# A change to a kernel

A Trainium2 kernel in raw Bass. Each change is traced through the code before it is run; then its result is given, and at the end why.

## The inputs

From the reference program:

~~~python
kernel_name = 'mk_seq_postln_d1_jaxref_r4_eec7fc'
_drawn_inputs = setup_inputs
def setup_inputs(seed: int=0):
    np.random.seed(seed)
    _w = jnp.asarray
    def _L0_attn_setup():
        import jax, jax.numpy as jnp
        import numpy as np
        B, T, C = (2, 512, 256)
        N_HEAD = 16
        HEAD_DIM = C // N_HEAD
        ATTN_MODE = 'local'
        LOCAL_ATTN_CTX = 64
        def build_mask(n, attn_mode, local_attn_ctx):
            i = jnp.arange(n)[:, None]
            j = jnp.arange(n)[None, :]
            causal = j <= i
            if attn_mode == 'all':
                return causal
            if attn_mode == 'local':
                return causal & (j >= i - local_attn_ctx)
            if attn_mode == 'strided':
                return causal & (j % local_attn_ctx == 0)
            raise ValueError(attn_mode)
        key = jax.random.key(seed)
        k1, k2, k3 = jax.random.split(key, 3)
        s = 0.02
        return {'x': jax.random.normal(k1, (B, T, C), dtype=jnp.float32), 'W_attn': jax.random.normal(k2, (C, 3 * C), dtype=jnp.float32) * s, 'b_attn': jnp.zeros((3 * C,), dtype=jnp.float32), 'W_proj': jax.random.normal(k3, (C, C), dtype=jnp.float32) * s, 'b_proj': jnp.zeros((C,), dtype=jnp.float32)}
    _L0_attn_in = _L0_attn_setup()
    def _L0_ffn_setup():
        import jax, jax.numpy as jnp
        import numpy as np
        LN_EPS = 1e-12
        key = jax.random.key(seed)
        ks = jax.random.split(key, 8)
        B, S, H, I, E = (4, 512, 256, 1024, 8)
        sH = 1.0 / np.sqrt(H)
        sI = 1.0 / np.sqrt(I)
        return {'hidden_states': jax.random.normal(ks[0], (B, S, H), dtype=jnp.float32), 'Wr': jax.random.uniform(ks[1], (E, H), jnp.float32, -sH, sH), 'W1': jax.random.uniform(ks[2], (E, H, I), jnp.float32, -sH, sH), 'b1': jax.random.uniform(ks[3], (E, I), jnp.float32, -sH, sH), 'Wo': jax.random.uniform(ks[4], (I, H), jnp.float32, -sI, sI), 'bo': jax.random.uniform(ks[5], (H,), jnp.float32, -sI, sI), 'gamma': jnp.ones((H,), jnp.float32), 'beta': jnp.zeros((H,), jnp.float32)}
    _L0_ffn_in = _L0_ffn_setup()
    _d = {'L0_attn_x': _L0_attn_in['x'], 'L0_attn_W_attn': _L0_attn_in['W_attn'], 'L0_attn_b_attn': _L0_attn_in['b_attn'], 'L0_attn_W_proj': _L0_attn_in['W_proj'], 'L0_attn_b_proj': _L0_attn_in['b_proj'], 'L0_ffn_Wr': _L0_ffn_in['Wr'], 'L0_ffn_W1': _L0_ffn_in['W1'], 'L0_ffn_b1': _L0_ffn_in['b1'], 'L0_ffn_Wo': _L0_ffn_in['Wo'], 'L0_ffn_bo': _L0_ffn_in['bo'], 'L0_ffn_gamma': _L0_ffn_in['gamma'], 'L0_ffn_beta': _L0_ffn_in['beta']}
    _x0 = _d['L0_attn_x']
    _d['L0_attn_x'] = jax.random.normal(jax.random.fold_in(jax.random.key(seed), 1), (2, 2048, 256), dtype=_x0.dtype)
    del _x0
    return _d
def setup_inputs(seed=0):
    import zlib
    import numpy as np
    out = dict(_drawn_inputs(seed))
    spreads = {'L0_attn_b_attn': (0.0, 0.1),
     'L0_attn_b_proj': (0.0, 0.1),
     'L0_ffn_gamma': (1.0, 0.2),
     'L0_ffn_beta': (0.0, 0.1)}
    factors = {'L0_attn_W_attn': 3.177, 'L0_ffn_b1': 8.0, 'L0_ffn_bo': 5.907}
    for name, (base, spread) in spreads.items():
        noise = np.random.default_rng([zlib.crc32(name.encode()), seed]).standard_normal(out[name].shape)
        drawn = base * np.exp(spread * noise) if base else spread * noise
        out[name] = jnp.asarray(drawn.astype(out[name].dtype))
    for name, factor in factors.items():
        out[name] = (out[name] * factor).astype(out[name].dtype)
    return out
~~~

## The kernel

This version passes the check below. Parts that the changes do not touch are left out, as marked.

~~~python
import concourse.bass as bass
from concourse import mybir
from contextlib import ExitStack
def attention_then_routed_ffn(
    nc: bass.Bass,
    x: bass.AP,
    w_attn: bass.AP,
    b_attn: bass.AP,
    w_proj: bass.AP,
    b_proj: bass.AP,
    w_router: bass.AP,
    w1: bass.AP,
# ... lines 13 to 18 left out
):
    f32, f16, bf16 = mybir.dt.float32, mybir.dt.float16, mybir.dt.bfloat16
    i32, u32 = mybir.dt.int32, mybir.dt.uint32
    ALU = mybir.AluOpType
    ACT = mybir.ActivationFunctionType
    AX = mybir.AxisListType
    P = 128
    B, T, C = x.shape
    E, _, I = w1.shape
    N = B * T
    HEADS = 16
    HD = C // HEADS
    BLK = 64
    SCALE = float(HD) ** -0.5
    TILES = N // P
    SEQ = T // P
    CC = C // P
    CH = HEADS // CC
    PAIRS = CH // 2
# ... lines 38 to 44 stand in the diff
    MASKED = -1e30
    ROW = C + 1
    NO_TOKEN = 1 << 20
    UNITS = E * CC
    assert UNITS * 2 == TILES and TILES % 2 == 0 and SLOT_TILES % 2 == 1
    x_rows = x.rearrange("b (t p) c -> (b t) p c", p=P)
# ... lines 51 to 57 stand in the diff
    ctx = ExitStack()
    with ctx:
        def sb(name, shape, dt):
            return ctx.enter_context(nc.sbuf_tensor(name, shape, dt))
        def sem(name):
            return ctx.enter_context(nc.semaphore(name))
# ... lines 64 to 67 left out
        wa = [sb(f"wa_{s}", [P, CC, 3 * C], f16) for s in ("hi", "lo")]
        wp = [sb(f"wp_{s}", [P, CC, C], f16) for s in ("hi", "lo")]
        wo = [sb(f"wo_{s}", [P, IC, C], f16) for s in ("hi", "lo")]
        w1s = [sb(f"w1_{s}", [P, UNITS, I], f16) for s in ("hi", "lo")]
# ... lines 72 to 83 left out
        ident = sb("ident", [P, P], f32)
# ... lines 85 to 88 left out
        before = sb("before", [P, P], bf16)
        ones_b = sb("ones_b", [P, P], bf16)
        fill = sb("fill", [P, ROW], f32)
        power, zero, eps_outer, eps_ffn = (sb(n, [P, 1], f32) for n in ("power", "zero", "eps_outer", "eps_ffn"))
        xin = [sb(f"xin{k}", [P, C], f32) for k in range(2)]
        xres = [sb(f"xres{k}", [P, C], f32) for k in range(2)]
        xT = [sb(f"xT_{s}", [P, CC, P], f16) for s in ("hi", "lo")]
# ... lines 96 to 102 left out
        probs = [sb(f"probs{u}", [P, PAIRS, P], f32) for u in range(UNITS_T)]
        rden = sb("rden", [P, CC, 2 * PAIRS], f32)
        att = sb("att", [P, 2, CC, PAIRS, HD], f32)
        attT = [sb(f"attT_{s}", [P, 2, 2, BLK], f16) for s in ("hi", "lo")]
        y = sb("y", [P, C], f32)
        stats = sb("stats", [P, 6], f32)
# ... lines 109 to 154 stand in the diff
        stats_a = sb("stats_a", [P, 6], f32)
# ... lines 156 to 160 left out
        rs_a = sb("rs_a", [P, 1], f32)
# ... lines 162 to 167 stand in the diff
        ps_s = [ps[:, 2 + k, :] for k in range(2)]
        ps_t = [ps[:, 4 + k, :] for k in range(2)]
        ps_o = ps[:, 6:6 + CC, 0:2 * PAIRS * 2 * (HD + 1)].rearrange("p c (n o) -> p c n o", o=2 * (HD + 1))
        ps_h = [ps[:, 2 * k:2 * k + 2, :] for k in range(2)]
        ps_y = [ps[:, 4 + k, 0:C] for k in range(2)]
        ps_sx = [ps[:, 6 + k, 0:CC * P].rearrange("p (k t) -> p k t", k=CC) for k in range(2)]
# ... lines 174 to 180 stand in the diff
        setupT_done, setupT_out = sem("setupT_done"), sem("setupT_out")
        xT_done, xh_done, xl_done = sem("xT_done"), sem("xh_done"), sem("xl_done")
        qk_done, qkh_done, qkl_done = sem("qk_done"), sem("qkh_done"), sem("qkl_done")
        kcar_done = sem("kcar_done")
        v_done, v_out, vlow_done, vhigh_done = sem("v_done"), sem("v_out"), sem("vlow_done"), sem("vhigh_done")
        s_done, mx_done, diag_done, st_done = sem("s_done"), sem("mx_done"), sem("diag_done"), sem("st_done")
        exp_done, pv_done = sem("exp_done"), sem("pv_done")
        rden_done, att_done, attT_done = sem("rden_done"), sem("att_done"), sem("attT_done")
# ... lines 189 to 199 stand in the diff
        sT_done, sh_done, sl_done = sem("sT_done"), sem("sh_done"), sem("sl_done")
        h_done, g_done, hh_done, hl_done = sem("h_done"), sem("g_done"), sem("hh_done"), sem("hl_done")
        ffn_done, y2_done, bna_done, mva_done = sem("ffn_done"), sem("y2_done"), sem("bna_done"), sem("mva_done")
# ... lines 203 to 206 left out
        out_st = [sem(f"out_st{k}") for k in range(2)]
        ATTN_LOADS, FFN_LOADS = 6, 6
        N_CONSTS = 1
        def apart(eng):
            eng.wait_ge(attn_w_ld, 16 * ATTN_LOADS)
        def variant(t):
            if isinstance(t, int):
# ... lines 214 to 228 stand in the diff
            body(0, 0, 0, True, True, True, False)
            body(1, 1, 0, True, True, True, True)
# ... lines 231 to 234 left out
            last = SLOT_TILES - 1
# ... lines 236 to 240 left out
        def _(sp):
# ... lines 242 to 245 left out
            sp.dma_start(bv[:, :], b_attn[2 * C:3 * C].unsqueeze(0).broadcast_to([P, C])).then_inc(attn_w_ld, 16)
            for o in range(2):
                sp.dma_start(wp_in[:, o, :], w_proj.rearrange("(n o d) c -> o n d c", o=2, d=HD)[o])\
# ... lines 249 to 256 stand in the diff
                    sp.dma_start(xin[p][:, :], x_rows[t + 2]).then_inc(xin_ld[p], 16)
                wait(sp, y_done, t - 1)
                sp.dma_start(xres[p][:, :], x_rows[t]).then_inc(xres_ld[p], 16)
                if p == 0:
                    wait(sp, w1l_done, 2 * hf)
                    sp.dma_start(w1_in[:, :], w1_units[hf]).then_inc(w1_ld, 16)
            for t in range(3):
                body(t, t % 2, t // 2)
            with sp.Fori(0, (TILES - 6) // 2) as i:
                body(2 * i + 3, 1, i + 1)
# ... lines 267 to 288 stand in the diff
                loads(2 * i + 3, 1, i + 1)
# ... lines 290 to 295 left out
        def _(pool):
            step = [0]
            def link(ins):
                step[0] += 1
                ins.then_inc(consts_step, 1)
                pool.wait_ge(consts_step, step[0])
            link(nc.gpsimd.memset(ident[:, :], 0.0))
            link(nc.gpsimd.affine_select(out=ident[:, :], in_=ident[:, :], compare_op=ALU.not_equal, fill=1.0,
# ... lines 304 to 310 stand in the diff
            link(nc.gpsimd.affine_select(out=band[:, :], in_=band[:, :], compare_op=ALU.is_ge, fill=0.0,
                                         base=HD - 1, pattern=[[HD, CH]], channel_multiplier=-1))
# ... lines 313 to 315 left out
            for e in range(2):
                r = slice(BLK * e, BLK * e + BLK)
                for sign, base in ((1, 0), (-1, BLK)):
                    link(nc.gpsimd.affine_select(
                        out=mask_q[r, :, :], in_=mask_q[r, :, :], compare_op=ALU.is_ge, fill=MASKED,
                        base=base, pattern=[[0, 2], [sign, P]], channel_multiplier=-sign))
# ... lines 322 to 326 left out
            nc.gpsimd.memset(k_[0][:, :, :, 0:BLK], 0.0)
# ... lines 328 to 346 stand in the diff
                    nc.gpsimd.tensor_tensor(k_[1 - p][:, :, :, 0:BLK], k_[p][:, :, :, P:P + BLK],
                                            zero[:, :].unsqueeze(2).unsqueeze(3).broadcast_to([P, 2, CC, BLK]),
                                            ALU.add)\
                        .then_inc(kcar_done, 1)
                def diagonals(u):
                    pool.wait_ge(mx_done, 4 * t + u + 1)
                    wait(pool, st_done, 4 * t + u - 1)
                    nc.gpsimd.tensor_tensor(
                        diag[u % 2][:, :, :], ident_b[:, :].unsqueeze(1).broadcast_to([P, PAIRS, P]),
                        mx[u % 2][:, :].unsqueeze(2).broadcast_to([P, PAIRS, P]), ALU.mult).then_inc(diag_done, 1)
                if cur:
                    diagonals(0)
                if prv:
                    pool.wait_ge(xres_ld[1 - p], 16 * (hf + p))
                    nc.gpsimd.tensor_tensor(xres[1 - p][:, :], xres[1 - p][:, :], bp[:, :], ALU.add)\
                        .then_inc(xrb_done, 1)
                if cur:
                    diagonals(1)
                    diagonals(2)
                if prv:
                    pool.wait_ge(mv_done, t)
                    wait(pool, x1_done, t - 1)
                    nc.gpsimd.tensor_tensor(veps[:, :], meanvar[:, 1:2], eps_outer[:, :], ALU.add)\
                        .then_inc(veps_done, 1)
                    pool.wait_ge(veps_done, t)
# ... lines 372 to 390 stand in the diff
                    pool.wait_ge(mva_done, j)
# ... lines 392 to 403 left out
                if norm:
# ... lines 405 to 409 left out
                    nc.gpsimd.tensor_tensor(rs_b[:, :], ve_b[:, :], power[:, :], ALU.pow)\
                        .then_inc(rsb_done, 1)
# ... lines 412 to 421 stand in the diff
        @block.scalar
        def _(act):
# ... lines 424 to 433 left out
            nc.scalar.activation(wp[0][:, :, :], wp_in[:, :, :], ACT.Copy, scale=W_UP).then_inc(whi_done, 1)
            act.wait_ge(ffn_w_ld, 16 * FFN_LOADS)
            nc.scalar.activation(wo[0][:, :, :], wo_in[:, :, :], ACT.Copy, scale=W_UP).then_inc(whi_done, 1)
# ... lines 437 to 443 stand in the diff
                    nc.scalar.activation(xT[0][:, :, :], ps_x, ACT.Copy).then_inc(xh_done, 1)
                if prv:
# ... lines 446 to 479 left out
                if prv:
                    act.wait_ge(x1T_done, t)
# ... lines 482 to 488 stand in the diff
                    act.wait_ge(sT_done, j + 3)
                    wait(act, h_done, 2 * j + 2)
                    nc.scalar.activation(sT[p][0][:, :, :], ps_sx[p], ACT.Copy).then_inc(sh_done, 1)
# ... lines 492 to 510 left out
        def _(dve):
# ... lines 512 to 519 left out
            nc.vector.scalar_tensor_tensor(wp[1][:, :, :], wp_in[:, :, :], W_UP, wp[0][:, :, :],
                                           ALU.mult, ALU.subtract).then_inc(wlo_done, 1)
# ... lines 522 to 528 stand in the diff
                    nc.vector.tensor_reduce(mx[u % 2][:, :], ps_s[u % 2].rearrange("p (a k) -> p a k", k=P),
                                            AX.X, ALU.max).then_inc(mx_done, 1)
                def spread(s):
                    for n in range(CH):
                        last = nc.vector.tensor_scalar(
# ... lines 534 to 536 left out
                if prv:
# ... lines 538 to 545 left out
                    for e in range(2):
                        r, own = slice(BLK * e, BLK * e + BLK), e * (HD + 1)
                        for c in range(CC):
                            last = nc.vector.tensor_tensor(
                                att[r, :, c, :, :].rearrange("p b a d -> p b a d"),
                                ps_o[r, c, :, own:own + HD].rearrange("p (b a) d -> p b a d", b=2),
# ... lines 552 to 566 stand in the diff
                    nc.vector.tensor_tensor(attT[1][:, :, :, :], ps_aT, attT[0][:, :, :, :], ALU.subtract)\
                        .then_inc(al_done, 1)
# ... lines 569 to 584 left out
                if prv:
                    dve.wait_ge(proj_done, t)
                    dve.wait_ge(xrb_done, t)
                    wait(dve, x1_done, t - 1)
                    nc.vector.scalar_tensor_tensor(y[:, :], ps_m[:, 0:C], W_DOWN, xres[1 - p][:, :],
                                                   ALU.mult, ALU.add).then_inc(y_done, 1)
                if cur:
                    maxima(2)
                if prv:
                    dve.wait_ge(y_done, t)
                    nc.vector.bn_stats(stats[:, :], y[:, :]).then_inc(bn_done, 1)
                    apart(dve)
                    dve.wait_ge(bn_done, t)
                    wait(dve, rstd_done, t - 1)
                    nc.vector.bn_aggr(meanvar[:, :], stats[:, :]).then_inc(mv_done, 1)
                if cur:
                    maxima(3)
                if nxt:
# ... lines 603 to 611 stand in the diff
                    spread(1).then_inc(qbd_done, 1)
# ... lines 613 to 615 left out
                    wait(dve, vhigh_done, t)
# ... lines 617 to 664 stand in the diff
                    a, b = half * IC // 2, (half + 1) * IC // 2
# ... lines 666 to 704 left out
                    nc.vector.bn_aggr(mv_b[:, :], stats_b[:, :]).then_inc(mvb_done, 1)
# ... lines 706 to 711 stand in the diff
                                            ALU.subtract, ALU.mult).then_inc(fin_done, 1)
            walk_slots(dve, body3)
        @block.tensor
        def _(pe):
            mm = nc.tensor.matmul
            def product(dst, left, right, start=True, stop=True):
                terms = [(l, r) for k in range(len(left)) for l, r in
                         ((left[k][0], right[k][0]), (left[k][1], right[k][0]), (left[k][0], right[k][1]))]
                for n, (l, r) in enumerate(terms):
                    last = mm(dst, l, r, start=start and n == 0, stop=stop and n == len(terms) - 1)
# ... lines 722 to 724 left out
            for k in range(CC):
                nc.tensor.transpose(ps[:, 1, k * E:(k + 1) * E], wr_in[:, k * P:(k + 1) * P], ident[0:E, 0:E])
# ... lines 727 to 733 stand in the diff
# ... lines 734 to 762 left out
                def values(u):
# ... lines 764 to 769 left out
                    for a in range(PAIRS):
                        h0 = CH * c + 2 * a
                        last = mm(ps_o[:, c, b * PAIRS + a, :], probs[u][:, a, :],
# ... lines 773 to 775 left out
                if cur:
                    scores(0)
# ... lines 778 to 783 stand in the diff
                if cur:
                    scores_t(0)
                    scores(1)
                if prv:
                    pe.wait_ge(att_done, t)
                    wait(pe, lg_out, t - 1)
                    for b in range(2):
                        last = nc.tensor.transpose(ps_m[:, b * P:(b + 1) * P],
# ... lines 792 to 794 left out
                if nxt:
# ... lines 796 to 798 left out
                    for m in range(2 * CC):
                        cols = slice(m * P, (m + 1) * P)
                        mm(ps_qk[:, m, :], bqk[:, cols], ones16[:, :], start=True, stop=False)
                        last = product(ps_qk[:, m, :], [(wa[0][:, k, cols], wa[1][:, k, cols]) for k in range(CC)],
                                       [(xT[0][:, k, :], xT[1][:, k, :]) for k in range(CC)], start=False)
                    last.then_inc(qk_done, 1)
                if cur:
                    less_maxima(0)
                if prv:
                    pe.wait_ge(al_done, t)
                    if isinstance(t, int):
                        pe.wait_ge(wlo_done, 4)
                    product(ps_m[:, 0:C], [tuple(attT[s][:, e, :, :].rearrange("p b q -> p (b q)") for s in range(2))
                                            for e in range(2)],
                            [(wp[0][:, e, :], wp[1][:, e, :]) for e in range(2)]).then_inc(proj_done, 1)
                if cur:
# ... lines 815 to 823 left out
                    less_maxima(3)
                if nxt:
                    wait(pe, y_done, t)
                    product(ps_m[:, 0:C], [(xT[0][:, k, :], xT[1][:, k, :]) for k in range(CC)],
                            [(wa[0][:, k, 2 * C:3 * C], wa[1][:, k, 2 * C:3 * C]) for k in range(CC)])\
# ... lines 829 to 839 stand in the diff
                if prv:
                    pe.wait_ge(x1T_out, t)
                    wait(pe, v_out, t + 2 if nxt else 0)
                    for k in range(CC):
# ... lines 844 to 853 stand in the diff
                    pe.wait_ge(xa_ld[p], 16 * (hf + 2))
                    wait(pe, sl_done, j + 1)
                    for k in range(CC):
                        last = nc.tensor.transpose(ps_sx[p][:, k, :], xa[p][:, k * P:(k + 1) * P], ident[:, :])
# ... lines 858 to 913 left out
~~~

## The check

Each version is built for the chip and then run in the instruction-level simulator with its race detector on. The run must end, and the outputs must be finite and agree with the reference within bounds. A version can fail by a data race, a semaphore race, a deadlock, NaN or inf, wrong values, a read of memory that it has not written, or a refusal by the build. The simulator fills memory that was never written with NaN and refuses most reads of bytes that still belong to an earlier tile.

## Change 1, to the kernel above

~~~diff
--- before.py
+++ after.py
@@ -38,7 +38,8 @@
     UNITS_T = CC * 2
     IC = I // P
     SLOT_TILES = TILES + E - 1
-    SLOTS = SLOT_TILES * P
+    REGION = N + P
+    SLOTS = E * REGION + (E - 1) * P
     W_UP = 64.0
     W_DOWN = 1.0 / W_UP
     EPS_OUTER, EPS_FFN = 1e-5, 1e-12
@@ -51,7 +52,6 @@
     out_rows = out.rearrange("b t c -> (b t) c")
     w1_units = w1.rearrange("e (k p) i -> (e k) p i", p=P)
     slots = nc.dram_tensor("slots", [SLOTS, ROW], f32, kind="Internal").ap()
-    slot_tiles = slots.rearrange("(j p) c -> j p c", p=P)
     def wait(eng, sem, count):
         if not isinstance(count, int) or count > 0:
             eng.wait_ge(sem, count)
@@ -109,46 +109,44 @@
         meanvar = sb("meanvar", [P, 2], f32)
         veps = sb("veps", [P, 1], f32)
         rstd = sb("rstd", [P, 1], f32)
-        x1 = sb("x1", [P, C], f32)
         x1T = sb("x1T", [P, CC, P], f32)
-        rows = sb("rows", [P, TILES, ROW], f32)
-        logits = sb("logits", [P, TILES, E], f32)
-        slab = [t[:, :, :].rearrange("p a q -> p (a q)")[:, n * TILES * E:(n + 1) * TILES * E]
-                for t in probs for n in range(2)]
+        row = [sb(f"row{k}", [P, ROW], f32) for k in range(2)]
+        two_tiles = sb("two_tiles", [P, 1], f32)
+        logits = [sb(f"logits{k}", [P, E], f32) for k in range(2)]
         desc = sb("desc", [P, E], f32)
-        top = sb("top", [P, TILES], f32)
-        hit = slab[0].rearrange("p (t e) -> p t e", e=E)
-        pick = slab[1].rearrange("p (t e) -> p t e", e=E)
-        first = sb("first", [P, TILES], f32)
-        onehot = sb("onehot", [P, TILES, E], bf16)
-        in_tile = slab[4].rearrange("p (e t) -> p e t", e=E)
-        ones_et = sb("ones_et", [P, E * TILES], f32)
-        upto = sb("upto", [P, E * TILES], f32)
-        ahead = slab[5].rearrange("p (e t) -> p e t", e=E)
-        total = sb("total", [P, E], f32)
-        thresholds = sb("thresholds", [P, E, TILES], f32)
-        over = slab[6].rearrange("p (e t) -> p e t", e=E)
-        ntiles = sb("ntiles", [P, E], f32)
-        tend = sb("tend", [P, E], f32)
-        tstart = sb("tstart", [P, E], f32)
-        shift = sb("shift", [P, E], f32)
-        place = slab[7].rearrange("p (e t) -> p e t", e=E)
-        place2 = slab[2].rearrange("p (t e) -> p t e", e=E)
-        place3 = slab[3].rearrange("p (t e) -> p t e", e=E)
-        slot_f = sb("slot_f", [P, TILES], f32)
-        slot_of = sb("slot_of", [P, TILES], i32)
-        tile_no = sb("tile_no", [1, SLOT_TILES, E - 1], f32)
-        past = sb("past", [1, SLOT_TILES, E - 1], f32)
+        top = sb("top", [P, 1], f32)
+        pick = sb("pick", [P, E], f32)
+        first = sb("first", [P, 1], f32)
+        onehot = sb("onehot", [P, E], bf16)
+        next_slot = sb("next_slot", [P, E], f32)
+        place = sb("place", [P, E], f32)
+        placed = sb("placed", [P, E], f32)
+        slot_f = sb("slot_f", [P, 1], f32)
+        slot_of = [sb(f"slot_of{k}", [P, 1], i32) for k in range(2)]
+        region_at = sb("region_at", [1, E], f32)
+        pad_at = sb("pad_at", [1, E], i32)
+        total = sb("total", [1, E], f32)
+        thresholds = sb("thresholds", [1, E, TILES], f32)
+        over = sb("over", [1, E, TILES], f32)
+        ntiles = sb("ntiles", [1, E], f32)
+        ones_e = sb("ones_e", [1, E], f32)
+        tend = sb("tend", [1, E], f32)
+        skip = sb("skip", [1, E], f32)
+        tile_no = sb("tile_no", [1, SLOT_TILES, E], f32)
+        past = sb("past", [1, SLOT_TILES, E], f32)
+        skipped = sb("skipped", [1, SLOT_TILES, E], f32)
+        offset = sb("offset", [1, SLOT_TILES], f32)
+        base_f = sb("base_f", [1, SLOT_TILES], f32)
+        base = sb("base", [1, SLOT_TILES], i32)
         expert_f = sb("expert_f", [1, SLOT_TILES], f32)
         expert = sb("expert", [1, SLOT_TILES], i32)
         xa = [sb(f"xa{k}", [P, C], f32) for k in range(2)]
         xr = [sb(f"xr{k}", [P, C], f32) for k in range(2)]
         token = [sb(f"token{k}", [P, 2], f32) for k in range(2)]
+        token_i = [sb(f"token_i{k}", [P, 1], i32) for k in range(2)]
         sT = [[sb(f"sT{k}_{s}", [P, CC, P], f16) for s in ("hi", "lo")] for k in range(2)]
-        free = rows[:, :, :].rearrange("p t c -> p (t c)")
-        g = [free[:, k * I:(k + 1) * I].rearrange("p (i t) -> p i t", i=IC) for k in range(2)]
-        h = [[free[:, 2 * I + n * (I // 2):2 * I + (n + 1) * (I // 2)].bitcast(f16)
-              .rearrange("p (i t) -> p i t", i=IC) for n in (2 * k, 2 * k + 1)] for k in range(2)]
+        g = [sb(f"g{k}", [P, IC, P], f32) for k in range(2)]
+        h = [[sb(f"h{k}_{s}", [P, IC, P], f16) for s in ("hi", "lo")] for k in range(2)]
         room = [qbd[k][:, :, :, :, :, :].rearrange("p s c b h q -> p (s c b h q)").bitcast(f32) for k in range(2)]
         xbo, xbe, fin = ([room[k][:, n * C:(n + 1) * C] for k in range(2)] for n in range(3))
         y2, ng, z = (room[n % 2][:, (3 + n // 2) * C:(4 + n // 2) * C] for n in range(3))
@@ -162,6 +160,7 @@
         rs_b = sb("rs_b", [P, 1], f32)
         ps = ctx.enter_context(nc.psum_tensor("ps", [P, 8, 512], f32))
         ps_x = ps[:, 0, 0:CC * P].rearrange("p (k t) -> p k t", k=CC)
+        ps_rank = ps[:, 0, CC * P:CC * P + 2 * E]
         ps_qk = ps[:, 0, :].rearrange("p (m t) -> p m t", m=2 * CC)
         ps_m = ps[:, 1, :]
         ps_aT = ps_m[:, 0:C].rearrange("p (b e q) -> p e b q", b=2, e=2)
@@ -174,7 +173,8 @@
         attn_w_ld, ffn_w_ld = sem("attn_w_ld"), sem("ffn_w_ld")
         xin_ld = [sem(f"xin_ld{k}") for k in range(2)]
         xres_ld = [sem(f"xres_ld{k}") for k in range(2)]
-        w1_ld, fill_st, disp_st = sem("w1_ld"), sem("fill_st"), sem("disp_st")
+        w1_ld, fill_st, pad_st = sem("w1_ld"), sem("fill_st"), sem("pad_st")
+        disp_st = [sem(f"disp_st{k}") for k in range(2)]
         consts_done, consts_step = sem("consts_done"), sem("consts_step")
         qbd_done = sem("qbd_done")
         whi_done, wlo_done = sem("whi_done"), sem("wlo_done")
@@ -189,11 +189,14 @@
         ah_done, al_done = sem("ah_done"), sem("al_done")
         proj_done, xrb_done, y_done = sem("proj_done"), sem("xrb_done"), sem("y_done")
         bn_done, mv_done, rstd_done = sem("bn_done"), sem("mv_done"), sem("rstd_done")
-        x1_done, row_done, x1T_done, x1T_out = sem("x1_done"), sem("row_done"), sem("x1T_done"), sem("x1T_out")
+        x1_done, number_done, x1T_done, x1T_out = sem("x1_done"), sem("number_done"), sem("x1T_done"), sem("x1T_out")
         lg_done, lg_out = sem("lg_done"), sem("lg_out")
         w1h_done, w1l_done = sem("w1h_done"), sem("w1l_done")
-        route_step, onehot_done, rank_done = sem("route_step"), sem("onehot_done"), sem("rank_done")
-        slots_known = sem("slots_known")
+        top_done, pick_done, first_done, onehot_done = sem("top_done"), sem("pick_done"), sem("first_done"), sem("onehot_done")
+        rank_done, place_done, next_done, placed_done = sem("rank_done"), sem("place_done"), sem("next_done"), sem("placed_done")
+        slotf_done, slot_done, pads_known = sem("slotf_done"), sem("slot_done"), sem("pads_known")
+        table_step, bases_known, slots_known = sem("table_step"), sem("bases_known"), sem("slots_known")
+        number_out = sem("number_out")
         xa_ld = [sem(f"xa_ld{k}") for k in range(2)]
         xr_ld = [sem(f"xr_ld{k}") for k in range(2)]
         token_ld = [sem(f"token_ld{k}") for k in range(2)]
@@ -214,15 +217,17 @@
                 return min(t % SEQ, 1)
             return (t % SEQ + (SEQ - 1)) // SEQ
         def walk_tokens(eng, body):
-            body(-1, 1, -1, True, False, False)
-            body(0, 0, 0, True, True, False)
-            body(1, 1, 0, True, True, True)
-            body(2, 0, 1, True, True, True)
-            with eng.Fori(0, (TILES - 4) // 2) as i:
-                body(2 * i + 3, 1, i + 1, True, True, True)
-                body(2 * i + 4, 0, i + 2, True, True, True)
-            body(TILES - 1, 1, (TILES - 1) // 2, False, True, True)
-            body(TILES, 0, TILES // 2, False, False, True)
+            body(-1, 1, -1, True, False, False, False)
+            body(0, 0, 0, True, True, False, False)
+            body(1, 1, 0, True, True, True, False)
+            for t in range(2, 5):
+                body(t, t % 2, t // 2, True, True, True, True)
+            with eng.Fori(0, (TILES - 6) // 2) as i:
+                body(2 * i + 5, 1, i + 2, True, True, True, True)
+                body(2 * i + 6, 0, i + 3, True, True, True, True)
+            body(TILES - 1, 1, (TILES - 1) // 2, False, True, True, True)
+            body(TILES, 0, TILES // 2, False, False, True, True)
+            body(TILES + 1, 1, TILES // 2, False, False, False, True)
         def walk_slots(eng, body):
             body(-2, 0, -1, True, False, False, False)
             body(-1, 1, -1, True, True, False, False)
@@ -249,8 +254,8 @@
                     .then_inc(attn_w_ld, 16)
             sp.dma_start(bp[:, :], b_proj.unsqueeze(0).broadcast_to([P, C])).then_inc(attn_w_ld, 16)
             sp.wait_ge(consts_done, N_CONSTS)
-            sp.dma_start(slot_tiles.rearrange("j p c -> p j c"),
-                         fill[:, :].unsqueeze(1).broadcast_to([P, SLOT_TILES, ROW])).then_inc(fill_st, 16)
+            sp.dma_start(slots[E * REGION:SLOTS, :].rearrange("(j p) c -> p j c", p=P),
+                         fill[:, :].unsqueeze(1).broadcast_to([P, E - 1, ROW])).then_inc(fill_st, 16)
             def body(t, p, hf):
                 if not isinstance(t, int) or t + 2 < TILES:
                     wait(sp, xT_done, t + 1)
@@ -267,22 +272,32 @@
                 body(2 * i + 4, 0, i + 2)
             for t in range(TILES - 3, TILES):
                 body(t, t % 2, t // 2)
+            sp.wait_ge(pads_known, 1)
+            for e in range(E):
+                at = sp.value_load(pad_at[0:1, e:e + 1], min_val=0, max_val=SLOTS - P)
+                sp.dma_start(slots[bass.ds(at, P), :], fill[:, :]).then_inc(pad_st, 16)
+            sp.wait_ge(bases_known, 1)
+            def rows_of(j, first, last):
+                at = sp.value_load(base[0:1, bass.ds(j, 1)], min_val=0, max_val=SLOTS - P)
+                return slots[bass.ds(at, P), first:last]
             sp.wait_ge(fill_st, 16)
-            sp.wait_ge(disp_st, 16 * TILES)
-            sp.dma_start(xa[0][:, :], slot_tiles[0][:, 0:C]).then_inc(xa_ld[0], 16)
-            sp.dma_start(xa[1][:, :], slot_tiles[1][:, 0:C]).then_inc(xa_ld[1], 16)
-            sp.dma_start(xr[0][:, :], slot_tiles[0][:, 0:C]).then_inc(xr_ld[0], 16)
+            sp.wait_ge(pad_st, 16 * E)
+            for k in range(2):
+                sp.wait_ge(disp_st[k], 16 * TILES // 2)
+            sp.dma_start(xa[0][:, :], rows_of(0, 0, C)).then_inc(xa_ld[0], 16)
+            sp.dma_start(xa[1][:, :], rows_of(1, 0, C)).then_inc(xa_ld[1], 16)
+            sp.dma_start(xr[0][:, :], rows_of(0, 0, C)).then_inc(xr_ld[0], 16)
             sp.wait_ge(sT_done, 1)
-            sp.dma_start(xa[0][:, :], slot_tiles[2][:, 0:C]).then_inc(xa_ld[0], 16)
+            sp.dma_start(xa[0][:, :], rows_of(2, 0, C)).then_inc(xa_ld[0], 16)
             def loads(j, p, hf):
                 if not isinstance(j, int) or j + 3 < SLOT_TILES:
                     sp.wait_ge(sT_done, j + 2)
-                    sp.dma_start(xa[1 - p][:, :], slot_tiles[j + 3][:, 0:C]).then_inc(xa_ld[1 - p], 16)
+                    sp.dma_start(xa[1 - p][:, :], rows_of(j + 3, 0, C)).then_inc(xa_ld[1 - p], 16)
                 if not isinstance(j, int) or j + 1 < SLOT_TILES:
                     wait(sp, xbe_done, j)
-                    sp.dma_start(xr[1 - p][:, :], slot_tiles[j + 1][:, 0:C]).then_inc(xr_ld[1 - p], 16)
-                wait(sp, out_st[p], 16 * hf)
-                sp.dma_start(token[p][:, :], slot_tiles[j][:, C - 1:ROW]).then_inc(token_ld[p], 16)
+                    sp.dma_start(xr[1 - p][:, :], rows_of(j + 1, 0, C)).then_inc(xr_ld[1 - p], 16)
+                wait(sp, number_out, j - 1)
+                sp.dma_start(token[p][:, :], rows_of(j, C - 1, ROW)).then_inc(token_ld[p], 16)
             for j in range(3):
                 loads(j, j % 2, j // 2)
             with sp.Fori(0, (SLOT_TILES - 7) // 2) as i:
@@ -304,7 +319,7 @@
                                          base=0, pattern=[[-1, P]], channel_multiplier=1))
             link(nc.gpsimd.tensor_copy(ident_b[:, :], ident[:, :]))
             link(nc.gpsimd.memset(fill[:, :], 0.0))
-            link(nc.gpsimd.memset(fill[:, C:ROW].bitcast(i32), NO_TOKEN))
+            link(nc.gpsimd.memset(fill[:, C:ROW], float(NO_TOKEN)))
             link(nc.gpsimd.memset(band[:, :], 1.0))
             link(nc.gpsimd.affine_select(out=band[:, :], in_=band[:, :], compare_op=ALU.is_ge, fill=0.0,
                                          base=0, pattern=[[-HD, CH]], channel_multiplier=1))
@@ -328,19 +343,23 @@
             link(nc.gpsimd.memset(ones_b[:, :], 1.0))
             link(nc.gpsimd.affine_select(out=before[:, :], in_=ones_b[:, :], compare_op=ALU.is_ge, fill=0.0,
                                          base=-1, pattern=[[1, P]], channel_multiplier=-1))
-            nc.gpsimd.iota(rows[:, :, C:ROW].bitcast(i32), pattern=[[P, TILES], [0, 1]], base=0,
-                           channel_multiplier=1)
+            for k in range(2):
+                nc.gpsimd.iota(row[k][:, C:ROW], pattern=[[0, 1]], base=k * P, channel_multiplier=1,
+                               allow_small_or_imprecise_dtypes=True)
+            for start in (next_slot[:, :], region_at[:, :]):
+                nc.gpsimd.iota(start, pattern=[[REGION, E]], base=0, channel_multiplier=0,
+                               allow_small_or_imprecise_dtypes=True)
             nc.gpsimd.iota(desc[:, :], pattern=[[-1, E]], base=E, channel_multiplier=0,
                            allow_small_or_imprecise_dtypes=True)
-            nc.gpsimd.memset(ones_et[:, :], 1.0)
-            for const, value in ((power, -0.5), (zero, 0.0), (eps_outer, EPS_OUTER), (eps_ffn, EPS_FFN)):
+            nc.gpsimd.memset(ones_e[:, :], 1.0)
+            for const, value in ((two_tiles, 2.0 * P), (power, -0.5), (zero, 0.0), (eps_outer, EPS_OUTER), (eps_ffn, EPS_FFN)):
                 nc.gpsimd.memset(const[:, :], value)
             nc.gpsimd.iota(thresholds[:, :, :], pattern=[[0, E], [P, TILES]], base=0, channel_multiplier=0,
                            allow_small_or_imprecise_dtypes=True)
-            nc.gpsimd.iota(tile_no[:, :, :], pattern=[[1, SLOT_TILES], [0, E - 1]], base=0,
+            nc.gpsimd.iota(tile_no[:, :, :], pattern=[[1, SLOT_TILES], [0, E]], base=0,
                            channel_multiplier=0, allow_small_or_imprecise_dtypes=True).then_inc(consts_done, 1)
             pool.wait_ge(attn_w_ld, 16 * ATTN_LOADS)
-            def body(t, p, hf, nxt, cur, prv):
+            def body(t, p, hf, nxt, cur, prv, old):
                 if cur:
                     pool.wait_ge(qkl_done, t + 1)
                     wait(pool, st_done, 4 * t)
@@ -372,19 +391,20 @@
                     nc.gpsimd.tensor_tensor(rstd[:, :], veps[:, :], power[:, :], ALU.pow).then_inc(rstd_done, 1)
                 if cur:
                     diagonals(3)
-                if prv:
+                if prv and not (isinstance(t, int) and t < 3):
+                    wait(pool, disp_st[1 - p], 16 * (hf + p - 1))
+                    nc.gpsimd.tensor_tensor(row[1 - p][:, C:ROW], row[1 - p][:, C:ROW], two_tiles[:, :], ALU.add)\
+                        .then_inc(number_done, 1)
+                if old:
                     apart(pool)
-                    pool.wait_ge(x1_done, t)
-                    nc.gpsimd.tensor_copy(rows[:, t - 1, 0:C], x1[:, :]).then_inc(row_done, 1)
+                    pool.wait_ge(slot_done, t - 1)
+                    pool.wait_ge(x1_done, t - 1)
+                    wait(pool, number_done, t - 3)
+                    nc.gpsimd.indirect_dma_start(
+                        out=slots, out_offset=bass.IndirectOffsetOnAxis(ap=slot_of[p][:, :], axis=0),
+                        in_=row[p][:, :], in_offset=None, bounds_check=SLOTS - 1, oob_is_err=False)\
+                        .then_inc(disp_st[p], 16)
             walk_tokens(pool, body)
-            pool.wait_ge(row_done, TILES)
-            pool.wait_ge(fill_st, 16)
-            pool.wait_ge(slots_known, 1)
-            for t in range(TILES):
-                nc.gpsimd.indirect_dma_start(
-                    out=slots, out_offset=bass.IndirectOffsetOnAxis(ap=slot_of[:, t:t + 1], axis=0),
-                    in_=rows[:, t, :], in_offset=None, bounds_check=SLOTS - 1, oob_is_err=False)\
-                    .then_inc(disp_st, 16)
             pool.wait_ge(ffn_w_ld, 16 * FFN_LOADS)
             def body3(j, p, hf, load, up, down, norm):
                 if norm:
@@ -412,10 +432,10 @@
                 if norm:
                     apart(pool)
                     pool.wait_ge(fin_done, j)
-                    pool.wait_ge(token_ld[1 - p], 16 * (hf + p))
+                    pool.wait_ge(number_out, j)
                     nc.gpsimd.indirect_dma_start(
                         out=out_rows,
-                        out_offset=bass.IndirectOffsetOnAxis(ap=token[1 - p][:, 1:2].bitcast(i32), axis=0),
+                        out_offset=bass.IndirectOffsetOnAxis(ap=token_i[1 - p][:, :], axis=0),
                         in_=fin[1 - p], in_offset=None, bounds_check=N - 1, oob_is_err=False)\
                         .then_inc(out_st[1 - p], 16)
             walk_slots(pool, body3)
@@ -437,7 +457,7 @@
             act.wait_ge(setupT_done, 1)
             nc.scalar.activation(wrT[:, :, :], ps[:, 1, 0:CC * E].rearrange("p (k e) -> p k e", k=CC), ACT.Copy)
             nc.scalar.activation(b1T[:, :], ps[:, 1, P:P + E * IC], ACT.Copy).then_inc(setupT_out, 1)
-            def body(t, p, hf, nxt, cur, prv):
+            def body(t, p, hf, nxt, cur, prv, old):
                 if nxt:
                     act.wait_ge(xT_done, t + 2)
                     wait(act, v_done, t + 1)
@@ -482,7 +502,8 @@
                     wait(act, lg_done, t - 1)
                     nc.scalar.activation(x1T[:, :, :], ps_x, ACT.Copy).then_inc(x1T_out, 1)
                     act.wait_ge(lg_done, t)
-                    nc.scalar.activation(logits[:, t - 1, :], ps_m[:, 0:E], ACT.Copy).then_inc(lg_out, 1)
+                    wait(act, onehot_done, t - 2)
+                    nc.scalar.activation(logits[1 - p][:, :], ps_m[:, 0:E], ACT.Copy).then_inc(lg_out, 1)
             walk_tokens(act, body)
             def body3(j, p, hf, load, up, down, norm):
                 if load:
@@ -522,7 +543,7 @@
             dve.wait_ge(whi_done, 4)
             nc.vector.scalar_tensor_tensor(wo[1][:, :, :], wo_in[:, :, :], W_UP, wo[0][:, :, :],
                                            ALU.mult, ALU.subtract).then_inc(wlo_done, 1)
-            def body(t, p, hf, nxt, cur, prv):
+            def body(t, p, hf, nxt, cur, prv, old):
                 def maxima(u):
                     dve.wait_ge(s_done, 4 * t + u + 1)
                     wait(dve, diag_done, 4 * t + u - 1)
@@ -552,15 +573,30 @@
                                 rden[r, c, :].rearrange("p (b a) -> p b a", b=2).unsqueeze(3)
                                 .broadcast_to([BLK, 2, PAIRS, HD]), ALU.mult)
                     last.then_inc(att_done, 1)
+                if old:
+                    dve.wait_ge(lg_out, t - 1)
+                    nc.vector.tensor_reduce(top[:, :], logits[p][:, :], AX.X, ALU.max).then_inc(top_done, 1)
                 if cur:
                     maxima(0)
+                if old:
+                    dve.wait_ge(top_done, t - 1)
+                    nc.vector.scalar_tensor_tensor(pick[:, :], logits[p][:, :], top[:, :], desc[:, :],
+                                                   ALU.is_equal, ALU.mult).then_inc(pick_done, 1)
                 if nxt:
                     dve.wait_ge(xh_done, t + 2)
                     wait(dve, v_done, t + 1)
                     nc.vector.tensor_tensor(xT[1][:, :, :], ps_x, xT[0][:, :, :], ALU.subtract)\
                         .then_inc(xl_done, 1)
+                if old:
+                    dve.wait_ge(pick_done, t - 1)
+                    nc.vector.tensor_reduce(first[:, :], pick[:, :], AX.X, ALU.max).then_inc(first_done, 1)
                 if cur:
                     maxima(1)
+                if old:
+                    dve.wait_ge(first_done, t - 1)
+                    wait(dve, rank_done, t - 2)
+                    nc.vector.tensor_scalar(onehot[:, :], desc[:, :], first[:, :], None, ALU.is_equal)\
+                        .then_inc(onehot_done, 1)
                 if prv:
                     dve.wait_ge(ah_done, t)
                     wait(dve, proj_done, t - 1)
@@ -603,9 +639,9 @@
                     spread(0)
                 if prv:
                     dve.wait_ge(rstd_done, t)
-                    wait(dve, x1T_done, t - 1)
-                    wait(dve, row_done, t - 1)
-                    nc.vector.tensor_scalar(x1[:, :], y[:, :], meanvar[:, 0:1], rstd[:, :],
+                    wait(dve, x1T_done, t - 2)
+                    wait(dve, disp_st[1 - p], 16 * (hf + p - 1))
+                    nc.vector.tensor_scalar(row[1 - p][:, 0:C], y[:, :], meanvar[:, 0:1], rstd[:, :],
                                             ALU.subtract, ALU.mult).then_inc(x1_done, 1)
                 if nxt:
                     dve.wait_ge(qkl_done, t + 2)
@@ -617,48 +653,45 @@
                     nc.vector.scalar_tensor_tensor(
                         v_cur[1 - p][:, :, 0:HD], ps_m[:, 0:C].rearrange("p (h d) -> p h d", h=HEADS), W_DOWN,
                         bv[:, :].rearrange("p (h d) -> p h d", h=HEADS), ALU.mult, ALU.add).then_inc(v_out, 1)
+                if old:
+                    dve.wait_ge(rank_done, t - 1)
+                    wait(dve, next_done, t - 2)
+                    nc.vector.tensor_tensor(place[:, :], ps_rank[:, 0:E], next_slot[:, :], ALU.add)\
+                        .then_inc(place_done, 1)
+                    nc.vector.tensor_tensor(next_slot[:, :], ps_rank[:, E:2 * E], next_slot[:, :], ALU.add)\
+                        .then_inc(next_done, 1)
+                    dve.wait_ge(place_done, t - 1)
+                    dve.wait_ge(onehot_done, t - 1)
+                    nc.vector.tensor_tensor(placed[:, :], place[:, :], onehot[:, :], ALU.mult).then_inc(placed_done, 1)
+                    dve.wait_ge(placed_done, t - 1)
+                    nc.vector.tensor_reduce(slot_f[:, :], placed[:, :], AX.X, ALU.add).then_inc(slotf_done, 1)
+                    apart(dve)
+                    dve.wait_ge(slotf_done, t - 1)
+                    wait(dve, disp_st[p], 16 * (hf - 1))
+                    nc.vector.tensor_copy(slot_of[p][:, :], slot_f[:, :]).then_inc(slot_done, 1)
             walk_tokens(dve, body)
             step = [0]
             def link(ins):
                 step[0] += 1
-                ins.then_inc(route_step, 1)
-                dve.wait_ge(route_step, step[0])
-            lg = logits[:, :, :]
-            over_e = lambda a: a.unsqueeze(2).broadcast_to([P, TILES, E])
-            per_e = desc[:, :].unsqueeze(1).broadcast_to([P, TILES, E])
-            dve.wait_ge(lg_out, TILES)
-            link(nc.vector.tensor_reduce(top[:, :], lg, AX.X, ALU.max))
-            link(nc.vector.tensor_tensor(hit[:, :, :], lg, over_e(top[:, :]), ALU.is_equal))
-            link(nc.vector.tensor_tensor(pick[:, :, :], hit[:, :, :], per_e, ALU.mult))
-            link(nc.vector.tensor_reduce(first[:, :], pick[:, :, :], AX.X, ALU.max))
-            nc.vector.tensor_tensor(onehot[:, :, :], per_e, over_e(first[:, :]), ALU.is_equal)\
-                .then_inc(onehot_done, 1)
-            dve.wait_ge(rank_done, 1)
-            tot_ps = ps[:, 1, 0:TILES * E].rearrange("p (t e) -> p e t", e=E)
-            link(nc.vector.tensor_copy(in_tile[:, :, :], tot_ps))
-            link(nc.vector.tensor_tensor_scan(upto[:, :], ones_et[:, :], in_tile[:, :, :].rearrange("p e t -> p (e t)"),
-                                              0.0, ALU.mult, ALU.add))
-            link(nc.vector.tensor_tensor(ahead[:, :, :], upto[:, :].rearrange("p (e t) -> p e t", e=E),
-                                         in_tile[:, :, :], ALU.subtract))
-            link(nc.vector.tensor_reduce(total[:, :], in_tile[:, :, :], AX.X, ALU.add))
-            link(nc.vector.tensor_tensor(over[:, :, :], total[:, :].unsqueeze(2).broadcast_to([P, E, TILES]),
+                ins.then_inc(table_step, 1)
+                dve.wait_ge(table_step, step[0])
+            dve.wait_ge(next_done, TILES)
+            nc.vector.tensor_copy(pad_at[:, :], next_slot[0:1, :]).then_inc(pads_known, 1)
+            link(nc.vector.tensor_tensor(total[:, :], next_slot[0:1, :], region_at[:, :], ALU.subtract))
+            link(nc.vector.tensor_tensor(over[:, :, :], total[:, :].unsqueeze(2).broadcast_to([1, E, TILES]),
                                          thresholds[:, :, :], ALU.is_gt))
             link(nc.vector.tensor_reduce(ntiles[:, :], over[:, :, :], AX.X, ALU.add))
-            link(nc.vector.tensor_tensor_scan(tend[:, :], ones_et[:, 0:E], ntiles[:, :], 0.0, ALU.mult, ALU.add))
-            link(nc.vector.tensor_tensor(tstart[:, :], tend[:, :], ntiles[:, :], ALU.subtract))
-            link(nc.vector.scalar_tensor_tensor(shift[:, :], tstart[:, :], float(P), ahead[:, :, 0],
-                                                ALU.mult, ALU.subtract))
-            link(nc.vector.tensor_tensor(place[:, :, :], ahead[:, :, :],
-                                         shift[:, :].unsqueeze(2).broadcast_to([P, E, TILES]), ALU.add))
-            link(nc.vector.tensor_tensor(place2[:, :, :], ps[:, 0, 0:TILES * E].rearrange("p (t e) -> p t e", e=E),
-                                         place[:, :, :].rearrange("p e t -> p t e"), ALU.add))
-            link(nc.vector.tensor_tensor(place3[:, :, :], place2[:, :, :], onehot[:, :, :], ALU.mult))
-            link(nc.vector.tensor_reduce(slot_f[:, :], place3[:, :, :], AX.X, ALU.add))
-            link(nc.vector.tensor_copy(slot_of[:, :], slot_f[:, :]))
+            nc.vector.tensor_scalar(skip[:, :], ntiles[:, :], -float(P), float(REGION), ALU.mult, ALU.add)
+            link(nc.vector.tensor_tensor_scan(tend[:, :], ones_e[:, :], ntiles[:, :], 0.0, ALU.mult, ALU.add))
             link(nc.vector.tensor_tensor(past[:, :, :], tile_no[:, :, :],
-                                         tend[0:1, 0:E - 1].unsqueeze(1).broadcast_to([1, SLOT_TILES, E - 1]),
-                                         ALU.is_ge))
-            link(nc.vector.tensor_reduce(expert_f[:, :], past[:, :, :], AX.X, ALU.add))
+                                         tend[:, :].unsqueeze(1).broadcast_to([1, SLOT_TILES, E]), ALU.is_ge))
+            link(nc.vector.tensor_tensor(skipped[:, :, :], past[:, :, :],
+                                         skip[:, :].unsqueeze(1).broadcast_to([1, SLOT_TILES, E]), ALU.mult))
+            link(nc.vector.tensor_reduce(offset[:, :], skipped[:, :, :], AX.X, ALU.add))
+            link(nc.vector.scalar_tensor_tensor(base_f[:, :], tile_no[:, :, 0], float(P), offset[:, :],
+                                                ALU.mult, ALU.add))
+            nc.vector.tensor_copy(base[:, :], base_f[:, :]).then_inc(bases_known, 1)
+            link(nc.vector.tensor_reduce(expert_f[:, :], past[:, :, 0:E - 1], AX.X, ALU.add))
             nc.vector.tensor_copy(expert[:, :], expert_f[:, :]).then_inc(slots_known, 1)
             def body3(j, p, hf, load, up, down, norm):
                 def split(j, buf, half):
@@ -706,6 +739,11 @@
                 if up:
                     split(j + 1, 1 - p, 0)
                 if norm:
+                    apart(dve)
+                    dve.wait_ge(token_ld[1 - p], 16 * (hf + p))
+                    wait(dve, out_st[1 - p], 16 * (hf + p - 1))
+                    nc.vector.tensor_copy(token_i[1 - p][:, :], token[1 - p][:, 1:2]).then_inc(number_out, 1)
+                if norm:
                     dve.wait_ge(rsb_done, j)
                     wait(dve, out_st[1 - p], 16 * (hf + p - 1))
                     nc.vector.tensor_scalar(fin[1 - p], z, mv_b[:, 0:1], rs_b[:, :],
@@ -727,7 +765,7 @@
             nc.tensor.transpose(ps[:, 1, P:P + E * IC], b1_in[:, :], ident[0:E * IC, 0:E * IC])\
                 .then_inc(setupT_done, 1)
             pe.wait_ge(setupT_out, 1)
-            def body(t, p, hf, nxt, cur, prv):
+            def body(t, p, hf, nxt, cur, prv, old):
                 var = variant(t) if cur else 0
                 def mask(b):
                     return mask_q[:, bass.ds(var, 1), :].rearrange("p a k -> p (a k)") if b == 0 else mask_q[:, 1, :]
@@ -778,6 +816,7 @@
                 if nxt:
                     pe.wait_ge(xin_ld[1 - p], 16 * (hf + p + 1))
                     wait(pe, x1T_out, t - 1)
+                    wait(pe, next_done, t - 2)
                     for k in range(CC):
                         last = nc.tensor.transpose(ps_x[:, k, :], xin[1 - p][:, k * P:(k + 1) * P], ident[:, :])
                     last.then_inc(xT_done, 1)
@@ -829,11 +868,19 @@
                         .then_inc(v_done, 1)
                 if cur:
                     values(2)
+                if old:
+                    pe.wait_ge(onehot_done, t - 1)
+                    wait(pe, qkl_done, t + 2 if nxt else 0)
+                    if not nxt:
+                        pe.wait_ge(x1T_out, t - 1)
+                        pe.wait_ge(next_done, t - 2)
+                    mm(ps_rank[:, 0:E], before[:, :], onehot[:, :], start=True, stop=True)
+                    mm(ps_rank[:, E:2 * E], ones_b[:, :], onehot[:, :], start=True, stop=True).then_inc(rank_done, 1)
                 if prv:
                     pe.wait_ge(x1_done, t)
                     wait(pe, qkl_done, t + 2 if nxt else 0)
                     for k in range(CC):
-                        last = nc.tensor.transpose(ps_x[:, k, :], x1[:, k * P:(k + 1) * P], ident[:, :])
+                        last = nc.tensor.transpose(ps_x[:, k, :], row[1 - p][:, k * P:(k + 1) * P], ident[:, :])
                     last.then_inc(x1T_done, 1)
                 if cur:
                     values(3)
@@ -844,10 +891,6 @@
                         last = mm(ps_m[:, 0:E], x1T[:, k, :], wrT[:, k, :], start=k == 0, stop=k == CC - 1)
                     last.then_inc(lg_done, 1)
             walk_tokens(pe, body)
-            pe.wait_ge(onehot_done, 1)
-            oh = onehot[:, :, :].rearrange("p t e -> p (t e)")
-            mm(ps[:, 0, 0:TILES * E], before[:, :], oh, start=True, stop=True)
-            mm(ps[:, 1, 0:TILES * E], ones_b[:, :], oh, start=True, stop=True).then_inc(rank_done, 1)
             TURNS = 17
             def body3(j, p, hf, load, up, down, norm):
                 if load:
~~~

### Trace

1. Hunks in order.
- `REGION`, `SLOTS`: DRAM `slots` grows to one region per expert plus a tail; `slot_tiles` removed.
- SBUF: `x1`, `rows`, slabs dropped; new `row[2]`, `logits[2]`, `onehot`, `next_slot`, `place`, `placed`, `slot_f`, `slot_of[2]`, tables, `token_i[2]`, separate `g`, `h`.
- `ps_rank` in bank 0, columns 256 to 271.
- Semaphores: `disp_st[2]`, `pad_st`, the routing chain, `number_done`, `number_out`.
- `walk_tokens`: flag `old`, trips up to t = TILES+1.
- SP: tail fill, pad DMAs, `rows_of`, token load waits `number_out`.
- Pool: float token numbers, iotas, number update, scatter in the loop, `token_i` as offset.
- ACT: `logits[1 - p]` copy.
- DVE: routing per tile, tables, `token_i` copy.
- PE: `next_done` wait, rank matmuls, transposes from `row`.

2. Constants. N = 4096, TILES = 32, CC = 2, E = 8, IC = 8, SLOT_TILES = 39, REGION = 4224, SLOTS = 33792 + 896 = 34688. Trips: -1 to 4, loop of 13 giving 5 to 30, then 31, 32, 33. `prv` runs t = 1..32, `old` t = 2..33, 32 each. After `old` trip t the routing semaphores stand at t-1. After `nxt` trip t, `xT_done` and `qkl_done` stand at t+2.

3. SBUF. Removed: `rows` 32896 B, `thresholds`, `ones_et`, `upto`, `logits` 1024 B each, `x1` 1024 B. Added: `g` 8192 B, `h` 8192 B, `row` 2056 B, `skipped` 1248 B, small tables. The total shrinks.

4. Bank 0, PE write against DVE read. The Trainium skill, "PSUM — Partial Sum Buffer", states that two engines on one bank and quadrant collide even at disjoint columns, so the guard must be by bank. In PE trip t the order in bank 0 is: x transposes, qk matmuls, rank matmuls, then the `row[1 - p]` transposes into `ps_x`. DVE trip t reads `ps_rank` in `place` and `next_slot` after `dve.wait_ge(rank_done, t - 1)`. Question: is the `row` transpose of trip t ordered against those two reads?
- The transpose waits on `x1_done >= t` and `qkl_done >= t + 2`. Both come from DVE work earlier in trip t than the `old` block: the `x1_done` write is printed before it, and DVE itself waits `qkl_done, t + 2` before it.
- Neither wait follows the reads. `next_done >= t - 1` would, and it appears only in the next trip's x transposes (`wait(pe, next_done, t - 2)` in trip t+1), after the `row` transpose.
- The reads do not wait for `x1T_done`. DVE's waits before the reads include `rank_done`, `next_done`, `vhigh_done`, and, for `v_cur`, the v product, which PE issues before the rank matmuls. `wait(dve, x1T_done, t - 2)` concerns two trips back.
- Trip t = 2: PE passes `onehot_done >= 1`, `qkl_done >= 4`, writes columns 256..271, `rank_done` = 1. PE needs only `x1_done >= 2` and then writes columns 0..255, all 128 partitions. DVE is released by the same `rank_done` = 1 and reads columns 256..271 on all 128 partitions.
The write and the reads share bank 0 and all four quadrants with no semaphore between them. This repeats for t = 2..32.

5. Bank 0, ACT read against DVE read. ACT trip t copies `x1T` from `ps_x` after `x1T_done >= t` and `lg_done >= t - 1`. Nothing there follows `next_done`, and DVE does not wait for `x1T_out`. The same page counts a ScalarE read against a VectorE read as a collision. A second unordered pair on bank 0, slightly later in the same trip.

6. Bank 0, the other neighbours. `ps_rank` overlaps `ps_qk[:, 2, 0:16]` in bytes. Rank matmuls after the qk readers: `wait(pe, qkl_done, t + 2 ...)`, which covers them if `qkl_done` is the last read; those lines are left out. qk matmuls of trip t+1 after DVE's rank reads: the x transposes wait `next_done >= t - 1` and matmuls complete in program order. `next_done` rides on the second read, behind `place` in DVE's strict FIFO. Without `nxt`, t = 31..33 wait `x1T_out >= t - 1` and `next_done >= t - 2`. Both rank matmuls are `start=True, stop=True` with nothing accumulating, so cleared bits do no harm.

7. DVE neighbours. `place` reads `next_slot` and the next instruction writes `next_slot` with no wait: a write after read on one queue, which the race detector may or may not accept; the Trainium skill does not say. After the loop `skip` is written unlinked, but two linked instructions lie before `skipped` reads it. `pad_at` follows `dve.wait_ge(next_done, TILES)`, reached at t = 33.

8. `row` and `disp_st`. Tile t-1 goes to `row[1 - p]` in trip t and is scattered as `row[p]` in trip t+1. t = 3: p = 1, hf = 1, wait `disp_st[0] >= 16`, met by the scatter in trip 2 of tile 0. t = 4: hf = 2, `disp_st[1] >= 16`, trip 3. t = 32: `disp_st[1] >= 240`, odd trips 3..31 give 15 scatters. `slot_of[p]`: t = 4 waits `disp_st[0] >= 16`, t = 5 `disp_st[1] >= 16`. Final count 16 scatters each, 256, equal to `16 * TILES // 2`. `number_done` after trip t is t-2; the scatter in trip t needs the update of trip t-1, count t-3, as written. Numbers start at k*128 + partition and step 256.

9. Cycle test, t = 3. Pool's scatter of trip 2 needs `slot_done >= 1`, from DVE trip 2, which needs `rank_done >= 1`, from PE trip 2, needing `onehot_done >= 1` and `qkl_done >= 4`. `onehot` needs `lg_out >= 1` from trip 1. DVE's wait on `disp_st[0]` lies in trip 3. Every edge points backward. ACT's `onehot_done >= t - 2` frees `logits[1 - p]`, last read in trip t-1.

10. Slot rows. Expert e fills e*4224 up to its count; the pad covers 128 rows from `next_slot`, at most row 4223 of the region. `base` for tile j is 128j plus the skips of passed experts: with n tiles before expert e it gives e*4224 + 128(j-n). Past all experts it gives 33792 + 128(j - total); total is at least 32, so at most 6 tiles in, inside the 7 filled. Pads and scatters name different rows, though pads are issued before the `disp_st` waits. Values stay below 2^24.

11. `token`. The load for j waits `number_out >= j - 1`, the copy of tile j-2 from the same buffer. The copy waits `token_ld` and `out_st`. SP register use of 8 + many `value_load` calls, including a register index in the loop, cannot be counted from the printed lines.

12. Weighing. Counts, addresses and written ranges agree, and no cycle shows. The first fault is step 4: the `row` transposes write bank 0 while DVE reads `ps_rank`, unordered on every schedule from t = 2. Steps 5 and 7 lead to the same class. A build refusal over the `value_load` calls is possible but not shown. The forecast is a PSUM bank conflict.

Verdict before the run: it fails with a data race (chance of passing: 14 in 100).

### Result

The version failed with a data race.

~~~text
PsumBankConflict: PSUM bank conflict (core 0): DVE READ(ps) and the earlier PE WRITE(ps) both use PSUM bank 0, partitions 0-31, and nothing orders them: the earlier instruction is PE instruction #335 and engine DVE is only synchronized with PE instructions through #333.
Prior Instruction I-3740 :  PE Matmult out=[dt.float32@ps_set+128:[[4096, 128], [1, 128]]] in=[dt.float32@ident_set:[[128, 128], [1, 128]], dt.float32@row1_set+128:[[257, 128], [1, 128]]] start_tensor_calc=True stop_tensor_calc=True is_transpose=True tile_size=(128, 128) tile_position=(0, 0)  update:S[x1T_done]++1
Current Instruction I-2398 : DVE TensorTensor wait:S[rank_done]>=1 out=[dt.float32@place_set:[[8, 128], [1, 8]]] in=[dt.float32@ps_set+256:[[4096, 128], [1, 8]], dt.float32@next_slot_set:[[8, 128], [1, 8]]] op=AluOpType.add  update:S[place_done]++1
~~~

## Trying a fix

Step 4 found it: PE #335, `x1T_done`'s transpose from `row1`, writes bank 0 while DVE, synchronized only through #333 by `rank_done`>=1, reads `ps_set+256` for `place`. The transposes must wait for `next_done >= t - 1`; that also orders step 5's ACT copy after both reads.

~~~diff
--- before.py
+++ after.py
@@ -879,4 +879,6 @@
                 if prv:
                     pe.wait_ge(x1_done, t)
+                    if old:
+                        pe.wait_ge(next_done, t - 1)
                     wait(pe, qkl_done, t + 2 if nxt else 0)
                     for k in range(CC):
~~~

The second DVE read carries `next_done`, so both reads end before the transposes and before ACT's copy of them. PE has already issued the rank matmuls and the v product, so no cycle shows; the left-out `vhigh_done` producer likely needs nothing later. At t = 1 `old` is false and no wait is added. What remains is the unwaited overwrite of `next_slot` after `place` reads it, and faults in the slot tables or loads that the stop hid. Chance of passing: 68 in 100.

The patched version passed the check.

The run confirms that the reads of `ps_rank` are now ordered before the `row` transposes; ACT's later copy is ordered by the code. The patched version was not run on a chip. It cures the fault and keeps the change whole, ending the overlap of these transposes with both adds, which was the fault, and also with DVE's `v_cur` write, which was not. `wait(pe, next_done, t - 2)` before the x transposes is now redundant but harmless. The forecast's `vhigh_done` remark guessed at left-out lines.

## Why change 1 failed

The rule is in the Trainium skill, "PSUM — Partial Sum Buffer": two engines on one bank and quadrant need an order even at disjoint columns. Before the change the loop had no rank result in bank 0. The rank matmuls and their DVE reads came after the token loop, so `qkl_done` and `x1_done` did not have to cover them.

On a chip an overlap in time raises `PSUM_COLLISION` and can corrupt the read ranks; not run.

The trace in hindsight. Step 4 decided it, naming the reported pair at t = 2.

Step 3, "Removed: ... `thresholds`": it stays, as `[1, E, TILES]`. Step 4, "appears only in the next trip's x transposes": `pe.wait_ge(next_done, t - 2)` also stands under `if not nxt`, before the `row` transposes but one count too low to cover the same trip's reads.

Step 5's pair is ordered in the patched version, since ACT's copy waits for the transposes and these wait for the reads. Step 7's `place`/`next_slot` pair stands there unchanged, and the checker accepts it; step 12 wrongly counted it with the races. Step 11's doubt is settled: the build succeeded.

Steps 4 and 6 rested on left-out lines for the producer of `qkl_done`.

To carry over. When a new PSUM result is placed in spare columns of a bank already in use, check each of its readers against its producer and against every access by another engine to the same bank and quadrant: the next PE write and the other engine's reads alike. Disjoint columns give no protection between two engines within one bank and quadrant.
